# Waits on the Vector engine for reuse of the shared incidence row and degree buffers, in a raw-semaphore two-layer graph network kernel

A Trainium2 kernel in raw Bass, reviewed for correctness before it was run.

## The reference

~~~python
import numpy as np
import jax
import jax.numpy as jnp
def _softmax(x, axis=-1):
    return jax.nn.softmax(x, axis=axis)
def _gelu(x):
    return jax.nn.gelu(x, approximate=True)
def _silu(x):
    return jax.nn.silu(x)
def _sigmoid(x):
    return jax.nn.sigmoid(x)
def _layernorm(x, axis=-1, eps=1e-05):
    m = jnp.mean(x, axis=axis, keepdims=True)
    v = jnp.var(x, axis=axis, keepdims=True)
    return (x - m) / jnp.sqrt(v + eps)
def _scatter_add(tgt, idx, src, axis=0):
    return tgt.at[idx].add(src)
def _segment_sum(src, seg, n):
    return jax.ops.segment_sum(src, seg, n)
kernel_name = 'mk_adj_resnorm_d2_adj_r2_41788c'
def setup_inputs(seed: int=0):
    np.random.seed(seed)
    _w = jnp.asarray
    def _rec_inputs():
        import jax
        import jax.numpy as jnp
        _gk = jax.random.key(seed)
        x = -0.0002928 + 1 * jax.random.normal(jax.random.fold_in(_gk, 1), (2048, 256), jnp.float32)
        _a = jax.random.bernoulli(jax.random.fold_in(_gk, 2), 0.00195312, (2048, 2048))
        _a = jnp.logical_or(_a, jnp.swapaxes(_a, -1, -2))
        _a = jnp.logical_or(_a, jnp.eye(2048, dtype=bool))
        _af = _a.astype(jnp.float32)
        _af = _af * jax.random.uniform(jax.random.fold_in(_gk, 3), (2048, 2048), jnp.float32, 0.05, 5.41998)
        adj = _af
        return (x, adj)
    x, adj = _rec_inputs()
    def _L0_gnn_setup():
        import jax, jax.numpy as jnp
        import numpy as np
        N = 4096
        D = 256
        EPS = 1e-12
        key = jax.random.key(seed)
        k1, k2 = jax.random.split(key)
        cur = jax.random.normal(k1, (N, D), dtype=jnp.float32)
        incidence_m = jax.random.normal(k2, (N, N), dtype=jnp.float32)
        return {'cur': cur, 'incidence_m': incidence_m}
    _L0_gnn_all = _L0_gnn_setup()
    _L0_gnn_in = {k: v for k, v in _L0_gnn_all.items() if k in ()}
    del _L0_gnn_all
    def _L1_gnn_setup():
        import jax, jax.numpy as jnp
        import numpy as np
        N = 4096
        D = 256
        key = jax.random.key(seed)
        ks = jax.random.split(key, 6)
        s = 1.0 / np.sqrt(D)
        return {'x': jax.random.normal(ks[0], (N, D), jnp.float32), 'spatial_encoding': jax.random.normal(ks[1], (N, N), jnp.float32), 'edge_encoding': jax.random.normal(ks[2], (N, N), jnp.float32), 'Wq': jax.random.normal(ks[3], (D, D), jnp.float32) * s, 'bq': jnp.zeros((D,), jnp.float32), 'Wk': jax.random.normal(ks[4], (D, D), jnp.float32) * s, 'bk': jnp.zeros((D,), jnp.float32), 'Wv': jax.random.normal(ks[5], (D, D), jnp.float32) * s, 'bv': jnp.zeros((D,), jnp.float32)}
    _L1_gnn_all = _L1_gnn_setup()
    _L1_gnn_in = {k: v for k, v in _L1_gnn_all.items() if k in ('Wq', 'bq', 'Wk', 'bk', 'Wv', 'bv')}
    del _L1_gnn_all
    return {'x': x, 'adj': adj, 'L1_gnn_Wq': _L1_gnn_in['Wq'], 'L1_gnn_bq': _L1_gnn_in['bq'], 'L1_gnn_Wk': _L1_gnn_in['Wk'], 'L1_gnn_bk': _L1_gnn_in['bk'], 'L1_gnn_Wv': _L1_gnn_in['Wv'], 'L1_gnn_bv': _L1_gnn_in['bv']}
def reference(x, adj, L1_gnn_Wq, L1_gnn_bq, L1_gnn_Wk, L1_gnn_bk, L1_gnn_Wv, L1_gnn_bv):
    import jax
    import jax.numpy as jnp
    def _L0_gnn_ref(cur, incidence_m):
        import jax, jax.numpy as jnp
        import numpy as np
        N = 4096
        D = 256
        EPS = 1e-12
        mask = incidence_m > 0
        head = jax.lax.stop_gradient(mask.astype(incidence_m.dtype))
        head = head / jnp.maximum(jnp.sqrt(jnp.sum(head * head, axis=-1, keepdims=True)), EPS)
        inc = incidence_m + head
        edge_fea = inc @ cur
        edge_degree = jnp.sum(inc, axis=-1, keepdims=True)
        return edge_fea / edge_degree
    def _L1_gnn_ref(x, spatial_encoding, edge_encoding, Wq, bq, Wk, bk, Wv, bv):
        import jax, jax.numpy as jnp
        import numpy as np
        N = 4096
        D = 256
        q = x @ Wq.T + bq
        k = x @ Wk.T + bk
        v = x @ Wv.T + bv
        scale = 1.0 / jnp.sqrt(jnp.asarray(q.shape[-1], q.dtype))
        a = q @ k.T * scale + spatial_encoding + edge_encoding
        attn = jax.nn.softmax(a, axis=-1)
        return attn @ v
    x = _layernorm(x + _L0_gnn_ref(x, adj), axis=-1)
    x = _layernorm(x + _L1_gnn_ref(x, adj, adj, L1_gnn_Wq, L1_gnn_bq, L1_gnn_Wk, L1_gnn_bk, L1_gnn_Wv, L1_gnn_bv), axis=-1)
    return x
_drawn_inputs = setup_inputs
def setup_inputs(seed=0):
    import zlib
    import numpy as np
    out = dict(_drawn_inputs(seed))
    spreads = {'L1_gnn_bq': (0.0, 0.332), 'L1_gnn_bk': (0.0, 0.8), 'L1_gnn_bv': (0.0, 0.1)}
    factors = {}
    for name, (base, spread) in spreads.items():
        noise = np.random.default_rng([zlib.crc32(name.encode()), seed]).standard_normal(out[name].shape)
        drawn = base * np.exp(spread * noise) if base else spread * noise
        out[name] = jnp.asarray(drawn.astype(out[name].dtype))
    for name, factor in factors.items():
        out[name] = (out[name] * factor).astype(out[name].dtype)
    return out
~~~

## The kernel before

This version failed with a data race:

~~~text
RaceCondition: Single-core race (core 0)
WRITE(inc) without proper synchronization with prior op READ(inc) which is DVE instruction #20, but this WRITE is only synchronized with DVE instructions through #18.
Prior Instruction I-1690 : DVE TensorTensor wait:S[hi_done]>=2 out=[dt.float16@row_lo1_set:[[2048, 128], [1, 2048]]] in=[dt.float32@inc_set:[[2048, 128], [1, 2048]], dt.float16@row_hi1_set:[[2048, 128], [1, 2048]]] op=AluOpType.subtract  update:S[lo_done]++1
Current Instruction I-1699 : DVE TensorScalarPtr wait:S[hi_done]>=2 out=[dt.float32@inc_set:[[2048, 128], [1, 2048]], dt.float32@deg_set:[[1, 128], [1, 1]]] in=[dt.bfloat16@mask_set:[[2048, 128], [1, 2048]], dt.float32@head_r_set:[[2, 128], [1, 1]], dt.float32@adj_s_set+4096:[[8192, 128], [1, 2048]]] op0=AluOpType.mult reverse0=False op1=AluOpType.add reverse1=False apply_transpose=False is_tensor_scalar_addr=False is_scalar_tensor_tensor=True is_tensor_tensor_scan=False negate_second_output=False  update:S[inc_done]++1
~~~

~~~python
from contextlib import ExitStack
import numpy as np
import concourse.bass as bass
from concourse import mybir
F32 = mybir.dt.float32
F16 = mybir.dt.float16
BF16 = mybir.dt.bfloat16
ALU = mybir.AluOpType
ACT = mybir.ActivationFunctionType
AX = mybir.AxisListType
P = 128
LANES = 4
BANK = LANES * P
X_SCALE = 1.0 / 8
W_SCALE = 16.0
Y_SCALE = 1.0 / 4
P_SHIFT = 12 * float(np.log(2.0))
LN_EPS = 1e-5
HEAD_EPS = 1e-12
def gnn_layers(nc, x, adj, wq, wk, wv_t, bq, bk, bv, out):
    N, D = x.shape
    NT = N // P
    KD = D // P
    NG = N // BANK
    HALF = N // 2
    RING = 4
    DEG_SCALE = 1.0 / (2.0 * float(np.sqrt(D)))
    assert N % BANK == 0 and KD == 2 and NT % RING == 0 and NT >= 10
    assert X_SCALE * Y_SCALE == DEG_SCALE
    with ExitStack() as ctx:
        def sb(name, shape, dt=F32):
            return ctx.enter_context(nc.sbuf_tensor(name, shape, dt))
        def ps(name, shape, dt=F32):
            return ctx.enter_context(nc.psum_tensor(name, shape, dt))
        def sem(name):
            return ctx.enter_context(nc.semaphore(name))
        ident = sb("ident", [P, P])
        ones = sb("ones", [P, P])
        minus_half = sb("minus_half", [P, 1])
        xs = sb("xs", [P, NT, D])
        x_split = sb("x_split", [P, NT, 2 * D], F16)
        wq_s = sb("wq_s", [P, KD, D])
        wk_s = sb("wk_s", [P, KD, D])
        wv_s = sb("wv_s", [P, KD, D])
        bq_s = sb("bq_s", [P, KD])
        bk_s = sb("bk_s", [P, KD])
        bv_s = sb("bv_s", [P, D])
        bq_wide = sb("bq_wide", [P, KD, P])
        g_hi = sb("g_hi", [P, KD, D], F16)
        g_lo = sb("g_lo", [P, KD, D], F16)
        y_bias = sb("y_bias", [P, KD])
        wv_u = sb("wv_u", [P, KD, D + 2])
        wv_hi = sb("wv_hi", [P, KD, D + 2], F16)
        wv_lo = sb("wv_lo", [P, KD, D + 2], F16)
        c_bias = sb("c_bias", [P, 1])
        adj_s = sb("adj_s", [P, RING, N])
        score = adj_s[:, RING - 2, :]
        prob = adj_s[:, RING - 1, :]
        sign = sb("sign", [P, N], BF16)
        mask = sb("mask", [P, N], BF16)
        inc = sb("inc", [P, N])
        count = sb("count", [P, 2])
        head_r = sb("head_r", [P, 2])
        row_hi = [sb(f"row_hi{i}", [P, N], F16) for i in range(2)]
        row_lo = [sb(f"row_lo{i}", [P, N], F16) for i in range(2)]
        t_hi = [sb(f"t_hi{i}", [P, NT, P], F16) for i in range(2)]
        t_lo = [sb(f"t_lo{i}", [P, NT, P], F16) for i in range(2)]
        deg = sb("deg", [P, 1])
        deg_parts = sb("deg_parts", [P, 2])
        deg_r = sb("deg_r", [P, NT])
        z = sb("z", [P, D])
        stats = sb("stats", [P, 6])
        mv = sb("mv", [P, 2])
        var_eps = sb("var_eps", [P, 1])
        rstd = sb("rstd", [P, 1])
        x1_t = [sb(f"x1_t{i}", [P, D]) for i in range(2)]
        xt_hi = sb("xt_hi", [P, KD, N], F16)
        xt_lo = sb("xt_lo", [P, KD, N], F16)
        v_split = sb("v_split", [P, NT, 2 * D], F16)
        c_row = sb("c_row", [P, NT])
        y_t = sb("y_t", [P, KD, N])
        yt_hi = [sb(f"yt_hi{i}", [P, KD, P], F16) for i in range(2)]
        yt_lo = [sb(f"yt_lo{i}", [P, KD, P], F16) for i in range(2)]
        chunk_max = sb("chunk_max", [P, NG])
        row_max = sb("row_max", [P, 1])
        top = sb("top", [P, 1])
        exp_bias = sb("exp_bias", [P, 1])
        den = [sb(f"den{i}", [P, 1]) for i in range(2)]
        den_r = sb("den_r", [P, 1])
        out_t = [sb(f"out_t{i}", [P, D]) for i in range(2)]
        ps_o = [ps(f"ps_o{i}", [P, BANK]) for i in range(2)]
        ps_s = [ps(f"ps_s{i}", [P, BANK]) for i in range(NG)]
        ps_xt = ps("ps_xt", [P, BANK])
        ps_v = ps("ps_v", [P, BANK])
        ps_y = ps_s[NG - 1]
        ps_w = ps_s[0]
        ps_b = ps_s[1]
        adj_loaded = [sem(f"adj_loaded{i}") for i in range(2)]
        adj_half_loaded = sem("adj_half_loaded")
        x_loaded = [sem(f"x_loaded{i}") for i in range(NG)]
        w_loaded = sem("w_loaded")
        const_ready = sem("const_ready")
        ident_ready = sem("ident_ready")
        x_hi_done = sem("x_hi_done")
        x_split_done = sem("x_split_done")
        bq_wide_done = sem("bq_wide_done")
        g_done = sem("g_done")
        g_hi_done = sem("g_hi_done")
        g_split_done = sem("g_split_done")
        w_bias_done = sem("w_bias_done")
        wv_u_done = sem("wv_u_done")
        wv_hi_done = sem("wv_hi_done")
        sign_done = sem("sign_done")
        mask0_done = sem("mask0_done")
        count_done = sem("count_done")
        head_floor = sem("head_floor")
        head_done = sem("head_done")
        inc0_done = sem("inc0_done")
        inc_done = sem("inc_done")
        hi0_done = sem("hi0_done")
        hi_done = sem("hi_done")
        lo0_done = sem("lo0_done")
        lo_done = sem("lo_done")
        turned0 = sem("turned0")
        hi_turned = [sem(f"hi_turned{i}") for i in range(2)]
        lo_turned = [sem(f"lo_turned{i}") for i in range(2)]
        prod_done = sem("prod_done")
        deg_done = sem("deg_done")
        deg_r_done = sem("deg_r_done")
        z_done = sem("z_done")
        stats_done = sem("stats_done")
        mv_done = sem("mv_done")
        var_done = sem("var_done")
        rstd_done = sem("rstd_done")
        x1_done = sem("x1_done")
        x1_kept = sem("x1_kept")
        xt_done = sem("xt_done")
        xt_hi_done = sem("xt_hi_done")
        xt_lo_done = sem("xt_lo_done")
        v_done = sem("v_done")
        v_hi_done = sem("v_hi_done")
        v_lo_done = sem("v_lo_done")
        y_done = sem("y_done")
        y_kept = sem("y_kept")
        y_hi_done = sem("y_hi_done")
        y_lo_done = sem("y_lo_done")
        qk_done = sem("qk_done")
        score_done = sem("score_done")
        row_max_done = sem("row_max_done")
        top_done = sem("top_done")
        bias_done = sem("bias_done")
        exp_done = sem("exp_done")
        den_r_done = sem("den_r_done")
        out_ready = sem("out_ready")
        out_stored = [sem(f"out_stored{i}") for i in range(2)]
        adj_rows = adj.rearrange("(t p) n -> t p n", p=P)
        out_rows = out.rearrange("(t p) d -> t p d", p=P)
        x_rows = x.rearrange("(t p) d -> p t d", p=P)
        XT = NT // NG
        def dma_count(n, b):
            return (n + 2 - b) * 8
        def wait_apart(eng, settled, *awaited):
            for reg, _, value in awaited:
                eng.reg_mov(reg, value)
            eng.wait_ge(settled, 1)
            for reg, semaphore, _ in awaited:
                eng.wait_ge(semaphore, reg)
        block = ctx.enter_context(nc.Block())
        @block.sync
        def _(sp):
            sp_value = sp.alloc_register("sp_value")
            sp_value2 = sp.alloc_register("sp_value2")
            def load_adj1(n, b):
                if not isinstance(n, int) or n >= RING:
                    sp.wait_ge(inc_done, n - (RING - 1))
                if not isinstance(n, int) or n >= 2:
                    sp.wait_ge(adj_loaded[b], dma_count(n - 2, b))
                sp.dma_start(adj_s[:, bass.ds(n % RING, 1), :], adj_rows[n, :, :]).then_inc(adj_loaded[b], 16)
            def load_adj2(t, b, first=False):
                if first:
                    sp.wait_ge(inc_done, NT - RING + t + 1)
                else:
                    sp.wait_ge(score_done, (t - 1) * NG)
                sp.dma_start(adj_s[:, b, :], adj_rows[t, :, :]).then_inc(adj_loaded[b], 16)
            def turn(n, b, first=False):
                free = [] if first else [(sp_value2, prod_done, n - 1)]
                wait_apart(sp, adj_loaded[0], (sp_value, hi_done, n + 1), *free)
                sp.dma_start_transpose(t_hi[b][:, :, :], row_hi[b][:, :]).then_inc(hi_turned[b], 16)
                wait_apart(sp, adj_loaded[0], (sp_value, lo_done, n + 1))
                sp.dma_start_transpose(t_lo[b][:, :, :], row_lo[b][:, :]).then_inc(lo_turned[b], 16)
            def store_out(t, b):
                sp.wait_ge(out_ready, t + 1)
                sp.dma_start(out_rows[t, :, :], out_t[b][:, :]).then_inc(out_stored[b], 16)
            sp.dma_start(adj_s[:, 0, 0:HALF], adj_rows[0, :, 0:HALF]).then_inc(adj_half_loaded, 16)
            sp.dma_start(adj_s[:, 0, HALF:N], adj_rows[0, :, HALF:N]).then_inc(adj_loaded[0], 16)
            load_adj1(1, 1)
            load_adj1(2, 0)
            load_adj1(3, 1)
            for h in range(2):
                hs = slice(h * HALF, (h + 1) * HALF)
                ts = slice(h * NT // 2, (h + 1) * NT // 2)
                sp.wait_ge(hi0_done, h + 1)
                sp.dma_start_transpose(t_hi[0][:, ts, :], row_hi[0][:, hs]).then_inc(
                    hi_turned[0] if h else turned0, 16)
                sp.wait_ge(lo0_done, h + 1)
                sp.dma_start_transpose(t_lo[0][:, ts, :], row_lo[0][:, hs]).then_inc(
                    lo_turned[0] if h else turned0, 16)
            turn(1, 1, first=True)
            with sp.Fori(2, NT - 3, 2) as n:
                for b in range(2):
                    load_adj1(n + b + 2, b)
                    turn(n + b, b)
            for b in range(2):
                load_adj2(b, b, first=True)
                turn(NT - 2 + b, b)
            turn(NT, 0)
            load_adj2(2, 0)
            turn(NT + 1, 1)
            load_adj2(3, 1)
            with sp.Fori(2, NT - 3, 2) as t:
                for b in range(2):
                    turn(t + b + NT, b)
                    load_adj2(t + b + 2, b)
                    store_out(t + b - 2, b)
            for b in range(2):
                turn(2 * NT - 2 + b, b)
                store_out(NT - 4 + b, b)
            for b in range(2):
                store_out(NT - 2 + b, b)
                sp.wait_ge(out_stored[b], 16 * (NT // 2))
        @block.gpsimd
        def _(pool):
            pool_value = pool.alloc_register("pool_value")
            nc.gpsimd.memset(minus_half[:, :], -0.5).then_inc(const_ready, 1)
            nc.gpsimd.memset(ones[:, :], 1.0).then_inc(const_ready, 1)
            nc.gpsimd.memset(ident[:, :], 0.0).then_inc(const_ready, 1)
            pool.wait_ge(const_ready, 3)
            nc.gpsimd.affine_select(out=ident[:, :], in_=ident[:, :], compare_op=ALU.not_equal, fill=1.0,
                                    base=0, pattern=[[-1, P]], channel_multiplier=1).then_inc(ident_ready, 1)
            def head_norm(n, b):
                wait_apart(pool, const_ready, (pool_value, count_done, n + 1))
                nc.gpsimd.tensor_scalar(head_r[:, b:b + 1], count[:, b:b + 1], HEAD_EPS ** 2, None,
                                        ALU.max).then_inc(head_floor, 1)
                pool.wait_ge(head_floor, n + 1)
                nc.gpsimd.tensor_tensor(head_r[:, b:b + 1], head_r[:, b:b + 1], minus_half[:, :],
                                        ALU.pow).then_inc(head_done, 1)
            def row_rstd(n):
                pool.wait_ge(var_done, n + 1)
                nc.gpsimd.tensor_tensor(rstd[:, :], var_eps[:, :], minus_half[:, :],
                                        ALU.pow).then_inc(rstd_done, 1)
            def keep_x1(t, b):
                pool.wait_ge(x1_done, t + 1)
                nc.gpsimd.tensor_tensor(xs[:, bass.ds(t, 1), :], x1_t[b][:, :], bv_s[:, :],
                                        ALU.add).then_inc(x1_kept, 1)
            for n in range(4):
                head_norm(n, n % 2)
            pool.wait_ge(w_loaded, 16 * 6)
            pool.wait_ge(x_split_done, NG)
            with pool.Fori(0, NT - 5, 2) as t:
                for b in range(2):
                    row_rstd(t + b)
                    head_norm(t + b + 4, b)
                    keep_x1(t + b, b)
            for t in range(NT - 4, NT):
                row_rstd(t)
                keep_x1(t, t % 2)
            with pool.Fori(0, NT) as t:
                row_rstd(t + NT)
        @block.tensor
        def _(pe):
            def weights():
                pe.wait_ge(w_loaded, 16 * 6)
                pe.wait_ge(bq_wide_done, KD)
                for m in range(KD):
                    for k in range(KD):
                        nc.tensor.matmul(ps_w[:, m * D:(m + 1) * D], wq_s[:, k, m * P:(m + 1) * P],
                                         wk_s[:, k, :], start=(k == 0), stop=(k == KD - 1))
                for m in range(KD):
                    for k in range(KD):
                        nc.tensor.matmul(ps_b[:, m:m + 1], wk_s[:, k, m * P:(m + 1) * P], bq_s[:, k:k + 1],
                                         start=(k == 0), stop=(k == KD - 1))
                for m in range(KD):
                    for k in range(KD):
                        nc.tensor.matmul(ps_b[:, KD + m:KD + m + 1], wq_s[:, k, m * P:(m + 1) * P],
                                         bk_s[:, k:k + 1], start=(k == 0), stop=(k == KD - 1))
                for k in range(KD):
                    last = nc.tensor.matmul(ps_b[:, 2 * KD:2 * KD + 1], bq_wide[:, k, :], bk_s[:, k:k + 1],
                                            start=(k == 0), stop=(k == KD - 1))
                last.then_inc(g_done, 1)
            def hi_part(b, right, js):
                for j in js:
                    for c in range(2):
                        nc.tensor.matmul(ps_o[b][:, 0:D], t_hi[b][:, j, :], right[:, j, c * D:(c + 1) * D],
                                         start=(j == 0 and c == 0), stop=False)
            def lo_part(b, right, js):
                for j in js:
                    last = nc.tensor.matmul(ps_o[b][:, 0:D], t_lo[b][:, j, :], right[:, j, 0:D],
                                            start=False, stop=(j == NT - 1))
                return last
            def product(n, b, right, free=True):
                if free:
                    pe.wait_ge(z_done, n - 1)
                pe.wait_ge(hi_turned[b], dma_count(n, b))
                hi_part(b, right, range(NT))
                pe.wait_ge(lo_turned[b], dma_count(n, b))
                lo_part(b, right, range(NT)).then_inc(prod_done, 1)
            def x1_transpose(t, b, first=False):
                pe.wait_ge(x1_done, t + 1)
                if not first:
                    pe.wait_ge(xt_lo_done, t)
                for k in range(KD):
                    last = nc.tensor.transpose(ps_xt[:, k * P:(k + 1) * P], x1_t[b][:, k * P:(k + 1) * P],
                                               ident[:, :])
                last.then_inc(xt_done, 1)
            def v_y_product(t, first=False):
                pe.wait_ge(xt_lo_done, t + 1)
                if not first:
                    pe.wait_ge(v_lo_done, t)
                xh = [xt_hi[:, k, bass.ts(t, P)] for k in range(KD)]
                xl = [xt_lo[:, k, bass.ts(t, P)] for k in range(KD)]
                for k in range(KD):
                    for a, (left, right) in enumerate(((xh, wv_hi), (xh, wv_lo), (xl, wv_hi))):
                        last = nc.tensor.matmul(ps_v[:, 0:D + 2], left[k], right[:, k, :],
                                                start=(k == 0 and a == 0), stop=(k == KD - 1 and a == 2))
                last.then_inc(v_done, 1)
                if not first:
                    pe.wait_ge(y_kept, t * KD)
                for m in range(KD):
                    gs = slice(m * P, (m + 1) * P)
                    for k in range(KD):
                        for a, (left, right) in enumerate(((g_hi, xh), (g_hi, xl), (g_lo, xh))):
                            last = nc.tensor.matmul(ps_y[:, gs], left[:, k, gs], right[k],
                                                    start=(k == 0 and a == 0), stop=(k == KD - 1 and a == 2))
                last.then_inc(y_done, 1)
            def layer1_step(s, b, z=True, vy=True, free=True):
                product(s, b, x_split, free)
                if z:
                    x1_transpose(s - 1, 1 - b, first=not vy)
                if vy:
                    v_y_product(s - 2, first=(vy == "first"))
            weights()
            for h in range(2):
                js = range(h * NT // 2, (h + 1) * NT // 2)
                pe.wait_ge(x_split_done, (h + 1) * NG // 2)
                pe.wait_ge(hi_turned[0] if h else turned0, 16)
                hi_part(0, x_split, js)
                pe.wait_ge(lo_turned[0] if h else turned0, 16 if h else 32)
                last = lo_part(0, x_split, js)
            last.then_inc(prod_done, 1)
            pe.wait_ge(ident_ready, 1)
            layer1_step(1, 1, vy=False, free=False)
            pe.wait_ge(wv_hi_done, 2)
            pe.wait_ge(g_split_done, KD)
            layer1_step(2, 0, vy="first")
            layer1_step(3, 1)
            with pe.Fori(4, NT - 1, 2) as s:
                for b in range(2):
                    layer1_step(s + b, b)
            def qk_chunk(t, b, c, first):
                if c == 0:
                    pe.wait_ge(y_lo_done, t + 1)
                if not first:
                    pe.wait_ge(score_done, t * NG + (c + 1 - NG))
                cs = slice(c * BANK, (c + 1) * BANK)
                for k in range(KD):
                    for a, (left, right) in enumerate(((yt_hi[b], xt_hi), (yt_hi[b], xt_lo), (yt_lo[b], xt_hi))):
                        last = nc.tensor.matmul(ps_s[c][:, :], left[:, k, :], right[:, k, cs],
                                                start=(k == 0 and a == 0), stop=(k == KD - 1 and a == 2))
                last.then_inc(qk_done, 1)
            def layer2_step(t, b, qk=True, pv=True):
                if qk:
                    for c in range(NG):
                        qk_chunk(t, b, c, first=not pv and t == 0)
                if pv:
                    product(t + (NT - 2), b, v_split)
            v_y_product(NT - 2)
            for c in range(NG - 1):
                qk_chunk(0, 0, c, first=True)
            x1_transpose(NT - 1, 1)
            v_y_product(NT - 1)
            pe.wait_ge(y_kept, NT * KD)
            qk_chunk(0, 0, NG - 1, first=True)
            layer2_step(1, 1, pv=False)
            pe.wait_ge(v_lo_done, NT)
            with pe.Fori(2, NT - 1, 2) as t:
                for b in range(2):
                    layer2_step(t + b, b)
            for t in range(NT, NT + 2):
                layer2_step(t, t % 2, qk=False)
        @block.scalar
        def _(act):
            for g in range(NG):
                ts = slice(g * XT, (g + 1) * XT)
                act.dma_start(xs[:, ts, :], x_rows[:, ts, :]).then_inc(x_loaded[g], 16)
            act.dma_start(bq_s[:, :], bq).then_inc(w_loaded, 16)
            act.dma_start(bk_s[:, :], bk).then_inc(w_loaded, 16)
            act.dma_start(bv_s[:, :], bv).then_inc(w_loaded, 16)
            for name, src in ((wq_s, wq), (wk_s, wk), (wv_s, wv_t)):
                act.dma_start(name[:, :, :], src.rearrange("(k p) d -> p k d", p=P)).then_inc(w_loaded, 16)
            def sign_tile(n, b):
                act.wait_ge(adj_loaded[b], dma_count(n, b))
                if not isinstance(n, int) or n >= 2:
                    act.wait_ge(count_done, n)
                nc.scalar.activation(sign[:, :], adj_s[:, bass.ds(n % RING, 1), :], ACT.Sign).then_inc(sign_done, 1)
            def mask_tile(n, b):
                act.wait_ge(inc_done, n)
                act.wait_ge(sign_done, n)
                nc.scalar.activation(mask[:, :], sign[:, :], ACT.Relu,
                                     accum_out=count[:, b:b + 1]).then_inc(count_done, 1)
            def hi_tile(n, b, src, reuse=True):
                if reuse:
                    act.wait_ge(hi_turned[b], dma_count(n - 2, b))
                nc.scalar.copy(row_hi[b][:, :], src).then_inc(hi_done, 1)
            def xt_hi_tile(t):
                act.wait_ge(xt_done, t + 1)
                nc.scalar.activation(xt_hi[:, :, bass.ts(t, P)],
                                     ps_xt[:, 0:KD * P].rearrange("p (k n) -> p k n", k=KD),
                                     ACT.Copy, scale=X_SCALE).then_inc(xt_hi_done, 1)
            def v_y_tile(t):
                act.wait_ge(v_done, t + 1)
                nc.scalar.activation(c_row[:, bass.ds(t, 1)], ps_v[:, D:D + 1], ACT.Identity,
                                     scale=2 * DEG_SCALE / (X_SCALE * W_SCALE), bias=c_bias[:, :])
                nc.scalar.activation(v_split[:, bass.ds(t, 1), 0:D], ps_v[:, 0:D], ACT.Copy,
                                     scale=1.0 / (X_SCALE * W_SCALE)).then_inc(v_hi_done, 1)
                act.wait_ge(y_done, t + 1)
                for m in range(KD):
                    nc.scalar.activation(y_t[:, m, bass.ts(t, P)], ps_y[:, m * P:(m + 1) * P], ACT.Identity,
                                         scale=Y_SCALE / (X_SCALE * W_SCALE),
                                         bias=y_bias[:, m:m + 1]).then_inc(y_kept, 1)
            def layer1_step(s, b, inc_ahead=True, mask_ahead=True, xt=True, vy=True):
                if xt:
                    xt_hi_tile(s - 2)
                if vy:
                    v_y_tile(s - 3)
                if mask_ahead:
                    sign_tile(s + 3, 1 - b)
                if inc_ahead:
                    act.wait_ge(inc_done, s + 3)
                    hi_tile(s + 2, b, inc[:, :])
                if mask_ahead:
                    mask_tile(s + 3, 1 - b)
            for h in range(2):
                hs = slice(h * HALF, (h + 1) * HALF)
                act.wait_ge(inc0_done, h + 1)
                nc.scalar.copy(row_hi[0][:, hs], inc[:, hs]).then_inc(hi0_done, 1)
            act.wait_ge(hi0_done, 2)
            act.sem_inc(hi_done, 1)
            sign_tile(1, 1)
            act.wait_ge(inc_done, 1)
            act.wait_ge(sign_done, 1)
            nc.scalar.activation(mask[:, :], sign[:, :], ACT.Relu, accum_out=count[:, 1:2]).then_inc(count_done, 1)
            sign_tile(2, 0)
            act.wait_ge(inc_done, 2)
            hi_tile(1, 1, inc[:, :], reuse=False)
            mask_tile(2, 0)
            sign_tile(3, 1)
            act.wait_ge(inc_done, 3)
            hi_tile(2, 0, inc[:, :])
            mask_tile(3, 1)
            act.wait_ge(g_done, 1)
            for m in range(KD):
                nc.scalar.activation(g_hi[:, m, :], ps_w[:, m * D:(m + 1) * D], ACT.Copy,
                                     scale=W_SCALE).then_inc(g_hi_done, 1)
            act.wait_ge(wv_u_done, 2 * KD)
            nc.scalar.copy(wv_hi[:, :, :], wv_u[:, :, :]).then_inc(wv_hi_done, 1)
            act.wait_ge(w_bias_done, 2)
            layer1_step(1, 1, xt=False, vy=False)
            layer1_step(2, 0, vy=False)
            layer1_step(3, 1)
            with act.Fori(4, NT - 5, 2) as s:
                for b in range(2):
                    layer1_step(s + b, b)
            layer1_step(NT - 4, 0)
            layer1_step(NT - 3, 1, mask_ahead=False)
            layer1_step(NT - 2, 0, inc_ahead=False, mask_ahead=False)
            layer1_step(NT - 1, 1, inc_ahead=False, mask_ahead=False)
            layer1_step(NT, 0, inc_ahead=False, mask_ahead=False, xt=False)
            def y_hi_tile(t, b):
                nc.scalar.copy(yt_hi[b][:, :, :], y_t[:, :, bass.ts(t, P)]).then_inc(y_hi_done, 1)
            def layer2_step(t, b, first=False, y=True):
                act.wait_ge(bias_done, t + 1)
                if not first:
                    act.wait_ge(lo_done, t + NT)
                nc.scalar.activation(prob, score, ACT.Exp, scale=2.0, bias=exp_bias[:, :],
                                     accum_out=den[b][:, :]).then_inc(exp_done, 1)
                act.wait_ge(exp_done, t + 1)
                hi_tile(t + NT, b, prob)
                if y:
                    if not first:
                        act.wait_ge(qk_done, t * NG)
                    y_hi_tile(t + 1, 1 - b)
            act.wait_ge(y_kept, 2 * KD)
            y_hi_tile(0, 0)
            y_hi_tile(1, 1)
            xt_hi_tile(NT - 1)
            v_y_tile(NT - 2)
            v_y_tile(NT - 1)
            act.wait_ge(y_kept, NT * KD)
            layer2_step(0, 0, first=True, y=False)
            with act.Fori(1, NT - 2, 2) as t:
                for b in range(2):
                    layer2_step(t + b, 1 - b)
            layer2_step(NT - 1, 1, y=False)
        @block.vector
        def _(dve):
            dve_value = dve.alloc_register("dve_value")
            def inc_tile(n, b):
                dve.wait_ge(head_done, n + 1)
                dve.wait_ge(hi_done, n)
                nc.vector.scalar_tensor_tensor(
                    out=inc[:, :], in0=mask[:, :], scalar=head_r[:, b:b + 1],
                    in1=adj_s[:, bass.ds(n % RING, 1), :],
                    op0=ALU.mult, op1=ALU.add, accum_out=deg[:, :]).then_inc(inc_done, 1)
                dve.wait_ge(inc_done, n + 1)
                nc.vector.reciprocal(deg_r[:, bass.ds(n, 1)], deg[:, :]).then_inc(deg_r_done, 1)
            def lo_tile(n, b, src, reuse=True):
                dve.wait_ge(hi_done, n + 1)
                if reuse:
                    dve.wait_ge(lo_turned[b], dma_count(n - 2, b))
                nc.vector.tensor_tensor(row_lo[b][:, :], src, row_hi[b][:, :],
                                        ALU.subtract).then_inc(lo_done, 1)
            def residual(n, base, b, scale):
                dve.wait_ge(prod_done, n + 1)
                nc.vector.scalar_tensor_tensor(out=z[:, :], in0=ps_o[b][:, 0:D], scalar=scale,
                                               in1=base, op0=ALU.mult, op1=ALU.add).then_inc(z_done, 1)
                dve.wait_ge(z_done, n + 1)
                nc.vector.bn_stats(stats[:, :], z[:, :]).then_inc(stats_done, 1)
                wait_apart(dve, const_ready, (dve_value, stats_done, n + 1))
                nc.vector.bn_aggr(mv[:, :], stats[:, :]).then_inc(mv_done, 1)
                dve.wait_ge(mv_done, n + 1)
                nc.vector.tensor_scalar(var_eps[:, :], mv[:, 1:2], LN_EPS, None, ALU.add).then_inc(var_done, 1)
            def normalise(n, dst, done):
                dve.wait_ge(rstd_done, n + 1)
                nc.vector.tensor_scalar(dst, z[:, :], mv[:, 0:1], rstd[:, :], ALU.subtract,
                                        ALU.mult).then_inc(done, 1)
            def edge(t, b):
                dve.wait_ge(deg_r_done, t + 1)
                residual(t, xs[:, bass.ds(t, 1), :], b, deg_r[:, bass.ds(t, 1)])
            def x1_tile(t, b, reuse=True):
                if reuse:
                    dve.wait_ge(xt_done, t - 1)
                    dve.wait_ge(x1_kept, t - 1)
                normalise(t, x1_t[b][:, :], x1_done)
            def xt_lo_tile(t):
                dve.wait_ge(xt_hi_done, t + 1)
                nc.vector.scalar_tensor_tensor(out=xt_lo[:, :, bass.ts(t, P)],
                                               in0=ps_xt[:, 0:KD * P].rearrange("p (k n) -> p k n", k=KD),
                                               scalar=X_SCALE, in1=xt_hi[:, :, bass.ts(t, P)],
                                               op0=ALU.mult, op1=ALU.subtract).then_inc(xt_lo_done, 1)
            def v_lo_tile(t):
                dve.wait_ge(v_hi_done, t + 1)
                nc.vector.scalar_tensor_tensor(out=v_split[:, bass.ds(t, 1), D:2 * D], in0=ps_v[:, 0:D],
                                               scalar=1.0 / (X_SCALE * W_SCALE),
                                               in1=v_split[:, bass.ds(t, 1), 0:D],
                                               op0=ALU.mult, op1=ALU.subtract).then_inc(v_lo_done, 1)
            def layer1_step(s, b, ahead=True, xt=True, vy=True, reuse=True):
                edge(s - 1, 1 - b)
                if ahead:
                    inc_tile(s + 2, b)
                if xt:
                    xt_lo_tile(s - 2)
                if vy:
                    v_lo_tile(s - 3)
                x1_tile(s - 1, 1 - b, reuse)
                if ahead:
                    lo_tile(s + 2, b, inc[:, :])
            dve.wait_ge(adj_half_loaded, 16)
            nc.vector.tensor_scalar(mask[:, 0:HALF], adj_s[:, 0, 0:HALF], 0.0, 0.0, ALU.is_gt, ALU.add,
                                    accum_out=deg_parts[:, 0:1]).then_inc(mask0_done, 1)
            dve.wait_ge(adj_loaded[0], 16)
            nc.vector.tensor_scalar(mask[:, HALF:N], adj_s[:, 0, HALF:N], 0.0, 0.0, ALU.is_gt, ALU.add,
                                    accum_out=deg_parts[:, 1:2]).then_inc(mask0_done, 1)
            dve.wait_ge(mask0_done, 2)
            nc.vector.tensor_tensor(count[:, 0:1], deg_parts[:, 0:1], deg_parts[:, 1:2],
                                    ALU.add).then_inc(count_done, 1)
            def x_split_part(g):
                ts = slice(g * XT, (g + 1) * XT)
                dve.wait_ge(x_loaded[g], 16)
                nc.vector.tensor_copy(x_split[:, ts, 0:D], xs[:, ts, :]).then_inc(x_hi_done, 1)
                dve.wait_ge(x_hi_done, g + 1)
                nc.vector.tensor_tensor(x_split[:, ts, D:2 * D], xs[:, ts, :], x_split[:, ts, 0:D],
                                        ALU.subtract).then_inc(x_split_done, 1)
            dve.wait_ge(head_done, 1)
            for h in range(2):
                hs = slice(h * HALF, (h + 1) * HALF)
                nc.vector.scalar_tensor_tensor(
                    out=inc[:, hs], in0=mask[:, hs], scalar=head_r[:, 0:1], in1=adj_s[:, 0, hs],
                    op0=ALU.mult, op1=ALU.add, accum_out=deg_parts[:, h:h + 1]).then_inc(inc0_done, 1)
            dve.wait_ge(inc0_done, 2)
            nc.vector.tensor_tensor(deg[:, :], deg_parts[:, 0:1], deg_parts[:, 1:2],
                                    ALU.add).then_inc(deg_done, 1)
            for h in range(2):
                hs = slice(h * HALF, (h + 1) * HALF)
                dve.wait_ge(hi0_done, h + 1)
                nc.vector.tensor_tensor(row_lo[0][:, hs], inc[:, hs], row_hi[0][:, hs],
                                        ALU.subtract).then_inc(lo0_done, 1)
            dve.wait_ge(deg_done, 1)
            nc.vector.reciprocal(deg_r[:, 0:1], deg[:, :]).then_inc(deg_r_done, 1)
            dve.wait_ge(lo0_done, 2)
            dve.sem_inc(lo_done, 1)
            dve.sem_inc(inc_done, 1)
            for g in range(NG):
                x_split_part(g)
            inc_tile(1, 1)
            lo_tile(1, 1, inc[:, :], reuse=False)
            dve.wait_ge(w_loaded, 16 * 6)
            dve.wait_ge(const_ready, 2)
            for k in range(KD):
                nc.vector.tensor_scalar(bq_wide[:, k, :], ones[:, :], bq_s[:, k:k + 1], None,
                                        ALU.mult).then_inc(bq_wide_done, 1)
                nc.vector.tensor_scalar(wv_u[:, k, 0:D], wv_s[:, k, :], W_SCALE, None,
                                        ALU.mult).then_inc(wv_u_done, 1)
            inc_tile(2, 0)
            lo_tile(2, 0, inc[:, :])
            dve.wait_ge(g_done, 1)
            nc.vector.tensor_scalar(y_bias[:, :], ps_b[:, 0:KD], Y_SCALE, None, ALU.mult).then_inc(w_bias_done, 1)
            nc.vector.tensor_scalar(c_bias[:, :], ps_b[:, 2 * KD:2 * KD + 1], 2 * DEG_SCALE, None,
                                    ALU.mult).then_inc(w_bias_done, 1)
            for k in range(KD):
                nc.vector.tensor_scalar(wv_u[:, k, D:D + 2], ps_b[:, KD + k:KD + k + 1].to_broadcast([P, 2]),
                                        W_SCALE, None, ALU.mult).then_inc(wv_u_done, 1)
            dve.wait_ge(g_hi_done, KD)
            for m in range(KD):
                nc.vector.scalar_tensor_tensor(out=g_lo[:, m, :], in0=ps_w[:, m * D:(m + 1) * D], scalar=W_SCALE,
                                               in1=g_hi[:, m, :], op0=ALU.mult,
                                               op1=ALU.subtract).then_inc(g_split_done, 1)
            dve.wait_ge(wv_hi_done, 1)
            nc.vector.tensor_tensor(wv_lo[:, :, :], wv_u[:, :, :], wv_hi[:, :, :], ALU.subtract).then_inc(wv_hi_done, 1)
            layer1_step(1, 1, xt=False, vy=False, reuse=False)
            layer1_step(2, 0, vy=False, reuse=False)
            layer1_step(3, 1)
            with dve.Fori(4, NT - 3, 2) as s:
                for b in range(2):
                    layer1_step(s + b, b)
            layer1_step(NT - 2, 0, ahead=False)
            layer1_step(NT - 1, 1, ahead=False)
            def score_chunk(t, b, c):
                if c == 0:
                    dve.wait_ge(adj_loaded[b], dma_count(t + NT, b))
                    if not isinstance(t, int) or t > 0:
                        dve.wait_ge(exp_done, t)
                wait_apart(dve, x_split_done, (dve_value, qk_done, t * NG + c + 1))
                cs = slice(c * BANK, (c + 1) * BANK)
                nc.vector.tensor_tensor_reduce(score[:, cs], ps_s[c][:, :], adj_s[:, b, cs], 1.0, -3.0e38,
                                               ALU.add, ALU.max, chunk_max[:, c:c + 1]).then_inc(score_done, 1)
            def softmax_bias(t):
                dve.wait_ge(score_done, t * NG + NG)
                nc.vector.tensor_reduce(row_max[:, :], chunk_max[:, :], AX.X, ALU.max).then_inc(row_max_done, 1)
                dve.wait_ge(row_max_done, t + 1)
                nc.vector.scalar_tensor_tensor(out=top[:, :], in0=row_max[:, :], scalar=2.0,
                                               in1=c_row[:, bass.ds(t, 1)], op0=ALU.mult,
                                               op1=ALU.add).then_inc(top_done, 1)
                dve.wait_ge(top_done, t + 1)
                nc.vector.scalar_tensor_tensor(out=exp_bias[:, :], in0=c_row[:, bass.ds(t, 1)], scalar=P_SHIFT,
                                               in1=top[:, :], op0=ALU.add, op1=ALU.subtract).then_inc(bias_done, 1)
            def attend(t, b):
                dve.wait_ge(exp_done, t + 1)
                nc.vector.reciprocal(den_r[:, :], den[b][:, :]).then_inc(den_r_done, 1)
                dve.wait_ge(den_r_done, t + 1)
                residual(t + NT, xs[:, bass.ds(t, 1), :], b, den_r[:, :])
            def out_tile(t, b, reuse=True):
                if reuse:
                    dve.wait_ge(out_stored[b], dma_count(t - 2, b))
                normalise(t + NT, out_t[b][:, :], out_ready)
            def y_lo_tile(t, b):
                dve.wait_ge(y_hi_done, t + 1)
                nc.vector.tensor_tensor(yt_lo[b][:, :, :], y_t[:, :, bass.ts(t, P)], yt_hi[b][:, :, :],
                                        ALU.subtract).then_inc(y_lo_done, 1)
            def layer2_step(t, b, z=True, y=True, reuse=True):
                if z:
                    attend(t - 3, 1 - b)
                for c in range(NG):
                    score_chunk(t, b, c)
                    if z and c == 1:
                        out_tile(t - 3, 1 - b, reuse)
                softmax_bias(t)
                if y:
                    y_lo_tile(t + 1, 1 - b)
                lo_tile(t + NT, b, prob)
            y_lo_tile(0, 0)
            y_lo_tile(1, 1)
            edge(NT - 1, 1)
            x1_tile(NT - 1, 1)
            v_lo_tile(NT - 3)
            score_chunk(0, 0, 0)
            score_chunk(0, 0, 1)
            xt_lo_tile(NT - 1)
            v_lo_tile(NT - 2)
            score_chunk(0, 0, 2)
            score_chunk(0, 0, 3)
            softmax_bias(0)
            v_lo_tile(NT - 1)
            lo_tile(NT, 0, prob)
            dve.wait_ge(x1_kept, NT)
            layer2_step(1, 1, z=False)
            layer2_step(2, 0, z=False)
            layer2_step(3, 1, reuse=False)
            layer2_step(4, 0, reuse=False)
            with dve.Fori(5, NT - 2, 2) as t:
                for b in range(2):
                    layer2_step(t + b, 1 - b)
            layer2_step(NT - 1, 1, y=False)
            for t in range(NT, NT + 3):
                attend(t - 3, (t - 3) % 2)
                out_tile(t - 3, (t - 3) % 2)
def kernel(x, adj, L1_gnn_Wq, L1_gnn_bq, L1_gnn_Wk, L1_gnn_bk, L1_gnn_Wv, L1_gnn_bv):
    import concourse.bacc as bacc
    from concourse.bass_utils import run_bass_kernel_spmd
    def blocks(b):
        return np.ascontiguousarray(np.asarray(b).reshape(-1, P).T)
    nc = bacc.Bacc("TRN2", target_bir_lowering=False, num_devices=1)
    arrays = {
        "x": np.ascontiguousarray(x),
        "adj": np.ascontiguousarray(adj),
        "wq": np.ascontiguousarray(L1_gnn_Wq),
        "wk": np.ascontiguousarray(L1_gnn_Wk),
        "wv_t": np.ascontiguousarray(np.asarray(L1_gnn_Wv).T),
        "bq": blocks(L1_gnn_bq),
        "bk": blocks(L1_gnn_bk),
        "bv": np.ascontiguousarray(np.broadcast_to(np.asarray(L1_gnn_bv), (P, L1_gnn_bv.shape[0]))),
    }
    args = [nc.dram_tensor(f"in_{k}", a.shape, mybir.dt.from_np(a.dtype), kind="ExternalInput").ap()
            for k, a in arrays.items()]
    out = nc.dram_tensor("out", arrays["x"].shape, F32, kind="ExternalOutput").ap()
    gnn_layers(nc, *args, out)
    result = run_bass_kernel_spmd(nc, [{f"in_{k}": a for k, a in arrays.items()}], core_ids=[0])
    return result.results[0]["out"]
~~~

## The change

The kernel runs a normalised-incidence aggregation and then an attention layer, each with residual and layer norm, pipelined over 16 row tiles with hand-written semaphores on all five engines. The change orders reuse of the single `inc` and `deg` buffers. Before `inc_tile(n)` overwrites them, it waits until `lo_tile(n-1)` has finished reading `inc` (`lo_done >= n`) and the reciprocal of tile n-1 has finished reading `deg` (`deg_r_done >= n`). The old wait on `hi_done` is dropped because `lo_tile` already waits for it.

~~~diff
--- before.py
+++ after.py
@@ -505,9 +505,10 @@
         def _(dve):
             dve_value = dve.alloc_register("dve_value")
             def inc_tile(n, b):
                 dve.wait_ge(head_done, n + 1)
-                dve.wait_ge(hi_done, n)
+                dve.wait_ge(lo_done, n)
+                dve.wait_ge(deg_r_done, n)
                 nc.vector.scalar_tensor_tensor(
                     out=inc[:, :], in0=mask[:, :], scalar=head_r[:, b:b + 1],
                     in1=adj_s[:, bass.ds(n % RING, 1), :],
                     op0=ALU.mult, op1=ALU.add, accum_out=deg[:, :]).then_inc(inc_done, 1)
~~~

## The check

The check is the build for the chip, then a run in the instruction-level simulator with its race detector on. The run must end, and the outputs must be finite and agree with the reference within bounds. The ways it can end:

A. it passes
B. a data race: two accesses to the same memory (SBUF, PSUM or DRAM) that nothing orders, a PSUM bank conflict among them
C. a semaphore race: a wait that different increments can meet, or an increment or clear that is not ordered with a wait and can change what the wait sees
D. deadlock or hang: instructions wait on each other for ever, whether the build finds the cycle, the simulator stops, or the run times out
E. NaN or inf turns up in an output or on the way
F. wrong values: finite, but they differ from the reference by more than the check allows
G. a read of memory that was never written or still holds another tile's data, or an access out of bounds
H. the build refuses the kernel: no space, an operand or instruction that the hardware rules do not allow, or a check of the builder such as low-precision accumulation
I. the chip stops the program with an error

## The review, before the run

**The edit.** `lo_done` is 1 after the prologue's `sem_inc` and n after `lo_tile(n-1)`. `deg_r_done` is 1 after the prologue reciprocal and n after `inc_tile(n-1)`. Both producers precede `inc_tile(n)` in Vector program order, so no new cycle appears. `lo_tile(n-1)` waited for `hi_done >= n`, so ScalarE's read of `inc` stays covered. The reported race and its twin on `deg` are closed.

**The rule to apply elsewhere.** The tool message shows that Vector program order does not count. A write five instructions after the read was rejected because only #18 was known complete. A wait on a later Vector instruction covers all earlier ones. Every single-buffered tile that Vector both reads and rewrites needs a wait that covers the earlier access, or an explicit drain.

**Checked and safe.**
- `sign`: `count_done >= n` covers `mask_tile(n-1)`.
- `mask`: `inc_done >= n` covers its reader.
- `count`: two columns, and `inc_done` covers the head norm.
- `stats`: `z_done >= n+1` precedes its rewrite.
- `mv`: `stats_done >= n+1` comes after the earlier `normalise`.
- `var_eps`: the previous `normalise` waited on `rstd_done`.
- `rstd`: Pool's `var_done >= n+1` covers the earlier reader.
- Adjacency ring: `inc_done >= n-3` frees the slot, and the `adj_loaded` wait keeps one load per semaphore in flight.
- Layer 2 `z`: `attend` waits on its own fresh `den_r_done` just before `residual`, which covers the last `normalise`.
- `score`, `prob`, `chunk_max`: covered by `exp_done`, `lo_done` and `row_max_done`.
- PSUM uses exactly eight banks, SBUF is about 186 KB per partition, and the earlier version already built.

**Least trusted: `z` in layer 1.** There is one `z`. `normalise` reads it (`nc.vector.tensor_scalar(dst, z[:, :], ...)`), and the next `residual` overwrites it (`out=z[:, :]`). The Vector instructions count out as follows:
- #35–#38: `residual(0)`, `bn_stats`, `bn_aggr`, `var_eps`
- #39, #40: `inc_tile(3)` and its reciprocal
- #41: `normalise(0)`, which reads `z`
- #42: `lo_tile(3)`
- #43: `residual(1)`, which writes `z`

What #43 knows about Vector:
- `inc_done >= 4` covers through #39.
- `hi_done >= 4` comes from ScalarE's `hi_tile(3)`, which waited on that same `inc_done`.
- `lo_turned[1] >= 16` is the transpose of tile 1, which is older.
- `deg_r_done >= 2` is #19.
- `prod_done >= 2` is PE's `product(1)`. PE waits on `x1_done >= 1` only afterwards, in `x1_transpose(0)`.

Nothing carries #41 to #43. Pool's `keep_x1(0)` also waits on `x1_done`, but Vector does not wait for its result before #43. This is the same write-after-read pattern as the reported race. The steady loop repeats it, because `product(s)` always precedes `x1_transpose(s-1)`. The new waits sit in `inc_tile`, after `edge`, so they do not help. A wait on `x1_done >= n` before a layer 1 `residual(n)` with n > 0 would close it.

**Second doubt: tile 0 halves.** The first-half transposes of `row_hi[0]` and `row_lo[0]` both signal `turned0`, which only PE waits on. `hi_tile(2, 0)` and `lo_tile(2, 0)` overwrite the whole rows after waiting only on `hi_turned[0]` or `lo_turned[0]`, the second halves. This is ordered only if the completion of the second-half transposes shows that the first-half transposes have finished reading the rows. The Trainium skill's page "DMA: Bandwidth & Descriptors" says completion on one issuing engine is not FIFO. PE's `turned0 >= 16` also has two unordered increments in flight, which could be reported as a semaphore race. The row overwrite probably comes first, since PE is still busy with `weights()`.

**Numerics.** The fp16 hi/lo splits keep the dominant terms, and the exponent shift 12·ln 2 keeps probabilities in fp16 range. Nothing here stands out.

Chances: A 4%, B 88%, C 4%, D 1%, E 0.5%, F 1%, G 0.5%, H 0.5%, I 0.5%.

Forecast: B

## The result

The version failed with a semaphore race.

~~~text
SemaphoreRace: PE (I-422) waits for semaphore $130 turned0 >= 16, which can be met by SP (I-60) (incremented it to 16) and also by SP (I-62) (incremented it to 32): on hardware the wait may pass after either.
~~~

## The repair

A later version passed the same check. Against the failing version:

~~~diff
--- before.py
+++ after.py
@@ -85,8 +85,8 @@
         row_max = sb("row_max", [P, 1])
         top = sb("top", [P, 1])
         exp_bias = sb("exp_bias", [P, 1])
-        den = [sb(f"den{i}", [P, 1]) for i in range(2)]
-        den_r = sb("den_r", [P, 1])
+        den = sb("den", [P, 1])
+        den_r = sb("den_r", [P, NT])
         out_t = [sb(f"out_t{i}", [P, D]) for i in range(2)]
         ps_o = [ps(f"ps_o{i}", [P, BANK]) for i in range(2)]
         ps_s = [ps(f"ps_s{i}", [P, BANK]) for i in range(NG)]
@@ -121,7 +121,8 @@
         hi_done = sem("hi_done")
         lo0_done = sem("lo0_done")
         lo_done = sem("lo_done")
-        turned0 = sem("turned0")
+        hi0_turned = sem("hi0_turned")
+        lo0_turned = sem("lo0_turned")
         hi_turned = [sem(f"hi_turned{i}") for i in range(2)]
         lo_turned = [sem(f"lo_turned{i}") for i in range(2)]
         prod_done = sem("prod_done")
@@ -201,10 +202,10 @@
                 ts = slice(h * NT // 2, (h + 1) * NT // 2)
                 sp.wait_ge(hi0_done, h + 1)
                 sp.dma_start_transpose(t_hi[0][:, ts, :], row_hi[0][:, hs]).then_inc(
-                    hi_turned[0] if h else turned0, 16)
+                    hi_turned[0] if h else hi0_turned, 16)
                 sp.wait_ge(lo0_done, h + 1)
                 sp.dma_start_transpose(t_lo[0][:, ts, :], row_lo[0][:, hs]).then_inc(
-                    lo_turned[0] if h else turned0, 16)
+                    lo_turned[0] if h else lo0_turned, 16)
             turn(1, 1, first=True)
             with sp.Fori(2, NT - 3, 2) as n:
                 for b in range(2):
@@ -342,9 +343,9 @@
             for h in range(2):
                 js = range(h * NT // 2, (h + 1) * NT // 2)
                 pe.wait_ge(x_split_done, (h + 1) * NG // 2)
-                pe.wait_ge(hi_turned[0] if h else turned0, 16)
+                pe.wait_ge(hi_turned[0] if h else hi0_turned, 16)
                 hi_part(0, x_split, js)
-                pe.wait_ge(lo_turned[0] if h else turned0, 16 if h else 32)
+                pe.wait_ge(lo_turned[0] if h else lo0_turned, 16)
                 last = lo_part(0, x_split, js)
             last.then_inc(prod_done, 1)
             pe.wait_ge(ident_ready, 1)
@@ -474,15 +475,16 @@
             layer1_step(NT - 3, 1, mask_ahead=False)
             layer1_step(NT - 2, 0, inc_ahead=False, mask_ahead=False)
             layer1_step(NT - 1, 1, inc_ahead=False, mask_ahead=False)
-            layer1_step(NT, 0, inc_ahead=False, mask_ahead=False, xt=False)
+            layer1_step(NT, 0, inc_ahead=False, mask_ahead=False)
             def y_hi_tile(t, b):
                 nc.scalar.copy(yt_hi[b][:, :, :], y_t[:, :, bass.ts(t, P)]).then_inc(y_hi_done, 1)
             def layer2_step(t, b, first=False, y=True):
                 act.wait_ge(bias_done, t + 1)
                 if not first:
+                    act.wait_ge(den_r_done, t)
                     act.wait_ge(lo_done, t + NT)
                 nc.scalar.activation(prob, score, ACT.Exp, scale=2.0, bias=exp_bias[:, :],
-                                     accum_out=den[b][:, :]).then_inc(exp_done, 1)
+                                     accum_out=den[:, :]).then_inc(exp_done, 1)
                 act.wait_ge(exp_done, t + 1)
                 hi_tile(t + NT, b, prob)
                 if y:
@@ -492,8 +494,8 @@
             act.wait_ge(y_kept, 2 * KD)
             y_hi_tile(0, 0)
             y_hi_tile(1, 1)
+            v_y_tile(NT - 2)
             xt_hi_tile(NT - 1)
-            v_y_tile(NT - 2)
             v_y_tile(NT - 1)
             act.wait_ge(y_kept, NT * KD)
             layer2_step(0, 0, first=True, y=False)
@@ -536,6 +538,8 @@
                                         ALU.mult).then_inc(done, 1)
             def edge(t, b):
                 dve.wait_ge(deg_r_done, t + 1)
+                if not isinstance(t, int) or t > 0:
+                    dve.wait_ge(x1_done, t)
                 residual(t, xs[:, bass.ds(t, 1), :], b, deg_r[:, bass.ds(t, 1)])
             def x1_tile(t, b, reuse=True):
                 if reuse:
@@ -654,11 +658,17 @@
                 dve.wait_ge(top_done, t + 1)
                 nc.vector.scalar_tensor_tensor(out=exp_bias[:, :], in0=c_row[:, bass.ds(t, 1)], scalar=P_SHIFT,
                                                in1=top[:, :], op0=ALU.add, op1=ALU.subtract).then_inc(bias_done, 1)
+            def prob_lo_tile(t, b):
+                dve.wait_ge(exp_done, t + 1)
+                nc.vector.reciprocal(den_r[:, bass.ds(t, 1)], den[:, :]).then_inc(den_r_done, 1)
+                lo_tile(t + NT, b, prob)
             def attend(t, b):
-                dve.wait_ge(exp_done, t + 1)
-                nc.vector.reciprocal(den_r[:, :], den[b][:, :]).then_inc(den_r_done, 1)
                 dve.wait_ge(den_r_done, t + 1)
-                residual(t + NT, xs[:, bass.ds(t, 1), :], b, den_r[:, :])
+                if not isinstance(t, int) or t > 0:
+                    dve.wait_ge(out_ready, t)
+                else:
+                    dve.wait_ge(x1_done, NT)
+                residual(t + NT, xs[:, bass.ds(t, 1), :], b, den_r[:, bass.ds(t, 1)])
             def out_tile(t, b, reuse=True):
                 if reuse:
                     dve.wait_ge(out_stored[b], dma_count(t - 2, b))
@@ -677,21 +687,22 @@
                 softmax_bias(t)
                 if y:
                     y_lo_tile(t + 1, 1 - b)
-                lo_tile(t + NT, b, prob)
+                prob_lo_tile(t, b)
             y_lo_tile(0, 0)
             y_lo_tile(1, 1)
+            xt_lo_tile(NT - 2)
+            v_lo_tile(NT - 3)
             edge(NT - 1, 1)
+            v_lo_tile(NT - 2)
             x1_tile(NT - 1, 1)
-            v_lo_tile(NT - 3)
             score_chunk(0, 0, 0)
             score_chunk(0, 0, 1)
             xt_lo_tile(NT - 1)
-            v_lo_tile(NT - 2)
             score_chunk(0, 0, 2)
             score_chunk(0, 0, 3)
             softmax_bias(0)
             v_lo_tile(NT - 1)
-            lo_tile(NT, 0, prob)
+            prob_lo_tile(0, 0)
             dve.wait_ge(x1_kept, NT)
             layer2_step(1, 1, z=False)
             layer2_step(2, 0, z=False)
~~~

## Which parts matter

Each of these was run through the same check:

- only the part of the repair at lines 495 to 539 (from `xt_hi_tile(NT - 1)`) of the failing version: failed with a semaphore race, as before
- only the part of the repair at lines 657 to 685 (from `def attend(t, b):`) of the failing version: was refused by the build ("IndexError: For AP AP { tensor: Py(0x7febdc16f380), offset: Int(0), ap: BoxedI64Pairs([[1, 128], [1, 1]]), const_val: None, runtime_checks: RuntimeChecks(None), dep_tracking_offset: None }, index DynSlice(start=1, size=1, step=1), with start_max=1, for dimension 1 is out of range [0, 1). This range may be overly conservative - you can refine it with nc.s_assert_within/ge/le() /   line 504, in gnn_layers: @block.vector /   line 704, in _: layer2_step(1, 1, z=False)")
- the repair without its part at lines 477 to 485 (from `layer1_step(NT, 0, inc_ahead=False, mask_ahead=False, xt=False)`) of the failing version: was refused by the build ("IndexError: too many indices for AP: access pattern is 1-dimensional, but 2 were indexed /   line 736, in kernel: gnn_layers(nc, *args, out) /   line 391, in gnn_layers: @block.scalar")
- the repair without its part at lines 495 to 539 (from `xt_hi_tile(NT - 1)`) of the failing version: failed with a data race ("RaceCondition: Single-core race (core 0) / WRITE(z) without proper synchronization with prior op READ(z) which is DVE instruction #41, but this WRITE is only synchronized with DVE instructions through #39. / Prior Instruction I-1740 : DVE TensorScalarPtr wait:S[rstd_done]>=1 out=[dt.float32@x1_t0_set:[[256, 128], [1, 256]]] in=[dt.float32@z_set:[[256, 128], [1, 256]], dt.float32@mv_set:[[2, 128], [1, 1]], dt.float32@rstd_set:[[1, 128], [1, 1]]] op0=AluOpType.subtract reverse0=False op1=AluOpType.mult reverse1=False apply_transpose=False is_tensor_scalar_")
- the repair without its part at lines 689 to 694 (from `v_lo_tile(NT - 2)`) of the failing version: failed with a data race ("PsumBankConflict: PSUM bank conflict (core 0): PE WRITE(ps_v) and the earlier DVE READ(ps_v) both use PSUM bank 7, partitions 0-31, and nothing orders them: the earlier instruction is DVE instruction #191 and engine PE is only synchronized with DVE instructions through #190. Two engines may not access one 2048-byte PSUM bank within the same 32-partition quadrant at the same time, reads included and whether or not their bytes overlap (here partitions 0-127 on DVE and 0-127 on PE): the bank is one single-ported RAM per partition and the hardware does not a")

## Why

**The cause.** SP's prologue loop sends two transposes to one semaphore. On the trip `h = 0`, the transpose into `t_hi[0]` ends in `hi_turned[0] if h else turned0, 16`, and the one into `t_lo[0]` ends in `lo_turned[0] if h else turned0, 16`. Between them SP waits only on `lo0_done`, which Vector raises and which says nothing about the first transfer having landed. Both can be in flight together.

PE then takes `pe.wait_ge(hi_turned[0] if h else turned0, 16)` as proof that the first half of `t_hi[0]` is there. The count can be 16 because the hi transpose finished, because the lo transpose finished, or from a mixture. These are the tool's two increments, to 16 and to 32. The second wait, for 32, is unambiguous because it needs both. The edit to `inc_tile` did not create this; those lines are unchanged.

**Why it comes before the `z` race.** `residual(1)` begins with `dve.wait_ge(prod_done, n + 1)`, so it needs `prod_done >= 2`. PE raises `prod_done` first after both `turned0` waits, and again in `layer1_step(1, ...)`. The ambiguous wait therefore precedes the second write of `z` in every schedule.

**What cures it.** The repair splits `turned0` into `hi0_turned` and `lo0_turned`, each with one 16-count increment and one wait for 16. This is a real cure: each wait can be met by one transfer only. Applying only the part at 495 to 539 leaves the semaphore race. Leaving only that part out gets past the semaphore and fails on `z`. The split applied alone was not run.

**Other faults in this version.**
- *`z`.* That run shows `WRITE(z)` against #41, known only through #39. The cure is `dve.wait_ge(x1_done, t)` in `edge`.
- *A hang (from the code, not run).* With NT = 16, ScalarE and Vector handle transposed tiles 0 to 13 and then jump to 15, so tile 14 is missing. PE's `v_y_product(NT - 2)` waits for `xt_lo_done >= 15`, and only 14 increments have been made. Vector's fifteenth is `xt_lo_tile(NT - 1)`, which stands after `score_chunk(0, 0, 0)`. That chunk needs `qk_done`, which PE raises only after `v_y_product(NT - 2)`. The repair drops `xt=False` and adds `xt_lo_tile(NT - 2)`.
- *Softmax denominators (from the code, not run).* `attend(t - 3)` runs in step t, after `exp` of tile t-1 has overwritten the same `den` parity. The repair takes the reciprocal at once into `den_r[:, t]` and makes ScalarE wait on `den_r_done`.

None of these has to do with the reported message.

**Runs that decide little.** The two builds that were refused are mixtures of old and new `den` or `den_r` shapes. The bank conflict on `ps_v` arises where `v_lo_tile(NT - 2)` stands twice, the new copy and the old one, so it describes that mixture and not the failing version.

**Not settled.** No run shows the hang or the denominator fault alone. The passing version still lets `hi_tile(2, 0)` and `lo_tile(2, 0)` overwrite tile 0's rows after waiting for the second-half transposes only. The check accepts this; no run shows whether the chip always would.

## On a chip

It could do harm: PE may read parts of `t_hi[0]` before they have landed and give wrong sums for row tile 0. The Trainium skill's page "DMA: Bandwidth & Descriptors" says that a transfer runs on up to 16 engines that finish independently, which its semaphore counts,, and that with two transfers in flight on one semaphore the later one's early completions can fill the earlier one's count, with stale partitions seen on trn2. How often this kernel's timing would open that window is not shown.

## The review in hindsight

The review named the cause but chose another letter. It wrote that "PE's `turned0 >= 16` also has two unordered increments in flight, which could be reported as a semaphore race", gave C 4% and forecast B on `z`.

The `z` race itself was right to the instruction number: a partial repair failed on #41, known only through #39. What went unchecked was which fault the run meets first. `residual` waits on `prod_done`, and PE's `turned0` waits stand before the first `prod_done` increment. That order is plain in the code and puts C ahead of the `z` race.

The step "The row overwrite probably comes first, since PE is still busy with `weights()`" also went wrong. It assumed the checker would object to that overwrite, yet the passing version keeps the same waits there.

Counts at the joint between the layers were not taken. The list of safe items never totals `xt_lo_done`, where 14 increments stand against a wait for 15, nor does it follow `den` over the three-step lag of `attend(t - 3)`. D at 1% and F at 1% were too sure, although neither decided this result.

## What to carry to other kernels

Give transfers that can be in flight together separate semaphores, or wait only for the full count of all of them. A wait for 16 on a semaphore that two unordered transfers raise can be met by either, while a wait for the full 32 cannot.

When several faults are found, order them by the waits that lead to each: the one whose instructions must all run before the other's can start is the one to expect first. Clearing one reported race only lets the run go further, so unchanged lines downstream need the same reading as the changed ones.
